# A change to a kernel

A Trainium2 kernel in raw Bass. Each change is traced through the code before it is run; then its result is given, and at the end why.

## The inputs

From the reference program:

~~~python
kernel_name = 'mk_conv_attn_hybrid_d2_conv_nchw256_r4_ddac19'
~~~

The reference program's inputs, by name, type and shape:

~~~text
x: float32 [4, 64, 56, 56]
L0_conv_w1c: float32 [32, 64]
L0_conv_b1c: float32 [32]
L0_conv_w2c: float32 [32, 64]
L0_conv_b2c: float32 [32]
L0_conv_w3c: float32 [64, 64]
L0_conv_b3c: float32 [64]
L0_conv_bn1_g: float32 [32]
L0_conv_bn1_b: float32 [32]
L0_conv_bn1_m: float32 [32]
L0_conv_bn1_v: float32 [32]
L0_conv_cw1: float32 [32, 32]
L0_conv_bn2_g: float32 [32]
L0_conv_bn2_b: float32 [32]
L0_conv_bn2_m: float32 [32]
L0_conv_bn2_v: float32 [32]
L0_conv_cw2: float32 [8, 32]
L0_conv_cw2_b: float32 [8]
L1_attn_att_w: float32 [192]
L1_attn_z_w: float32 [64, 128]
L1_attn_z_b: float32 [64]
L1_attn_r_w: float32 [64, 128]
L1_attn_r_b: float32 [64]
L1_attn_f_w: float32 [64, 128]
L1_attn_f_b: float32 [64]
L1_ffn_Wg: float32 [64, 8]
L1_ffn_bg: float32 [8]
L1_ffn_W1: float32 [8, 64, 256]
L1_ffn_b1: float32 [8, 256]
L1_ffn_W2: float32 [8, 256, 64]
L1_ffn_b2: float32 [8, 64]
~~~

## The kernel

This version passes the check below. Parts that the changes do not touch are left out, as marked.

~~~python
from contextlib import ExitStack
import numpy as np
import concourse.bass as bass
from concourse import mybir
F32 = mybir.dt.float32
F16 = mybir.dt.float16
ALU = mybir.AluOpType
ACT = mybir.ActivationFunctionType
AX = mybir.AxisListType
B, C, H, W = 4, 64, 56, 56
PIX = H * W
PAIRS = B // 2
# ... lines 13 to 18 left out
CH = ROWS * W
NCH = H // ROWS
# ... lines 21 to 30 left out
    at, out = 0, {}
# ... lines 32 to 42 left out
def conv_prepare(nc, x, consts, tok_c, cst, tok, x1, x2p, x3st, x3_dram, x3_sent):
    with ExitStack() as ctx:
        def sb(name, shape, dt=F32):
            return ctx.enter_context(nc.sbuf_tensor(name, shape, dt))
        def sem(name):
            return ctx.enter_context(nc.semaphore(name))
# ... lines 49 to 54 left out
        var = sb("cp_var", [128, PAIRS])
# ... lines 56 to 60 left out
        psx = ctx.enter_context(nc.psum_tensor("cp_psx", [128, 2, 4, BANK], F32))
# ... lines 62 to 80 left out
        def mat(name, i=0, n=128):
            a = CONV_COLS[name][0] + i * n
            return cst[:, a:a + n]
# ... lines 84 to 106 left out
                def link(ins):
                    n[0] += 1
                    ins.then_inc(dve, 1)
                    v.wait_ge(dve, n[0])
# ... lines 111 to 200 left out
def conv_main(nc, x, cst, front, win, x3_dram, x3_sent, conv_out, tres_in, last_in, early_added):
    with ExitStack() as ctx:
# ... lines 203 to 206 left out
        def sem(name):
            return ctx.enter_context(nc.semaphore(name))
        QCH = CH // NQ
        EXT = QCH // 2
        ND, RING = 3, 18
        diff = sb("cm_diff", [128, ND, NQ, CH])
        hid = sb("cm_hid", [128, 2, B, CH])
        lg = sb("cm_lg", [128, RING, CH])
# ... lines 215 to 254 left out
        def mat(name, n=128):
            a = CONV_COLS[name][0]
            return cst[:, a:a + n]
# ... lines 258 to 521 left out
TT = 128
NT = -(-PIX // TT)
LAST = PIX - (NT - 1) * TT
GROUP = 4
NG = -(-NT // GROUP)
E, HID = 8, 256
HT = E * HID // 128
EP = E // 2
# ... lines 530 to 536 left out
TVEC = {n: i for i, n in enumerate(["keep", "one", "wa", "wb", "wc", "bz", "br", "bf"])}
# ... lines 538 to 541 left out
def columns_of(k):
    return slice(k * CH, (k + 1) * CH) if isinstance(k, int) else bass.ds(k * CH, CH)
def tile_tokens(n):
    return TT if n < NT - 1 else LAST
def group_tiles(g):
    return range(GROUP * g, min(NT, GROUP * (g + 1)))
def attention(nc, tok, tres, xa, xhat, xT, xs, vh, vl, wa, attn, early_added, last_in, t1_dram, in_t, rden_dram):
    with ExitStack() as ctx:
# ... lines 550 to 553 left out
        def sem(name):
            return ctx.enter_context(nc.semaphore(name))
# ... lines 556 to 561 left out
        DP, DN = 16, CH // 16
# ... lines 563 to 571 left out
        halves = sb("at_halves", [DP, 2, DN])
        den = sb("at_den", [DP, DN])
        var = sb("at_var", [128, PAIRS, 2 * NT])
# ... lines 575 to 577 left out
        sq = flat[:, 0:NT * 128].rearrange("p (n c) -> p n c", c=128)
        hi = [attn[:, B - PAIRS + t, :].bitcast(F16)[:, 0:PIX] for t in range(PAIRS)]
        lo = [attn[:, B - PAIRS + t, :].bitcast(F16)[:, PIX:2 * PIX] for t in range(PAIRS)]
# ... lines 581 to 593 left out
        var_done = sem("at_var_done")
# ... lines 595 to 598 left out
        back_out = sem("at_back_out")
        hi_done = sem("at_hi_done")
        ready = sem("at_ready")
        chain = sem("at_chain")
        split = sem("at_split")
# ... lines 604 to 617 left out
        exp_done = sem("at_exp_done")
        sum_done = sem("at_sum_done")
# ... lines 620 to 626 left out
        def mat(name, i=0, n=128):
            a = TOK_COLS[name][0] + i * n
            return tok[:, a:a + n]
# ... lines 630 to 650 left out
        def back_bank(t, g):
            if t == 0:
                return ps_a if g % 2 else ps_m[:, RB - 1, :]
            return ps_s[:, 1, g % 2, :]
        def sum_rows(m):
            return slice(64, 128) if m % 2 == 0 else slice(0, 64)
        def group_rows(g):
            return tile_tokens(group_tiles(g)[-1])
# ... lines 659 to 663 left out
        with nc.Block() as block:
# ... lines 665 to 670 left out
                def stack(t):
                    sp.wait_ge(stored[t], 16)
                    sp.wait_ge(split, NG + t)
                    for i in range(2):
                        part = slice(64 * i, 64 * i + 64)
                        sp.dma_start(xs[0:64, 2 * t + i, :], hi[t][part, :]).then_inc(spread[2 * t + i], 16)
                        sp.dma_start(xs[64:128, 2 * t + i, :], lo[t][part, :]).then_inc(spread[2 * t + i], 16)
# ... lines 678 to 858 left out
            def _(act):
# ... lines 860 to 909 left out
                def first_half(t):
                    act.wait_ge(back_out, (t + 1) * NG)
                    act.activation(hi[t], xhat[:, t, :], ACT.Identity, bias=vec("one"),
                                   scale=vec("keep")).then_inc(hi_done, 1)
# ... lines 914 to 923 left out
            def _(v):
                n = [0]
                def link(ins):
                    n[0] += 1
                    ins.then_inc(chain, 1)
                    v.wait_ge(chain, n[0])
# ... lines 930 to 936 left out
                def by_row(tile, g):
                    tiles = group_tiles(g)
                    return tile[0:group_rows(g), tiles[0]:tiles[-1] + 1, :].rearrange("p n (i c) -> p (n i) c", i=2)
                def add(t):
# ... lines 941 to 954 left out
                def lower(g):
                    at = group_columns(g)
                    v.wait_ge(hi_done, g + 1)
                    v.scalar_tensor_tensor(out=lo[0][:, at], in0=back_bank(0, g)[:, 0:at.stop - at.start],
                                           scalar=vec("keep"), in1=hi[0][:, at], op0=ALU.mult,
                                           op1=ALU.subtract).then_inc(split, 1)
                def second_half(t):
                    v.wait_ge(hi_done, NG + t)
                    v.scalar_tensor_tensor(out=lo[t], in0=xhat[:, t, :], scalar=vec("keep"), in1=hi[t],
                                           op0=ALU.mult, op1=ALU.subtract).then_inc(split, 1)
# ... lines 965 to 974 left out
                for i in range(2):
                    part = slice(64 * i, 64 * i + 64)
# ... lines 977 to 980 left out
                for i in range(2):
                    part = slice(64 * i, 64 * i + 64)
                    v.tensor_copy(proj[part, i, 63:64], vec("wa")[part])
# ... lines 984 to 1002 left out
                def invert(n):
# ... lines 1004 to 1006 left out
                    v.reciprocal(den[:, :], den[:, :]).then_inc(inverted, 1)
                def body(b, q, i, par):
                    step = (b, q) if isinstance(q, int) else None
                    for e in range(RO):
                        if b < B:
                            v.wait_ge(rough_done, i * RO + e + 1)
                            v.tensor_reduce(mpart[:, e // NCH, e % NCH:e % NCH + 1], ps_m[0:NORM, e % RB, 0:CH],
                                            AX.X, ALU.max).then_inc(rough_max, 1)
# ... lines 1015 to 1027 left out
                    if b < B:
                        v.wait_ge(rough_max, i * RO + RO)
                        v.tensor_reduce(mtop[:, :], mpart[:, :, :], AX.X, ALU.max).then_inc(top_done, 1)
# ... lines 1031 to 1040 left out
def gates_and_experts(nc, tok, ffn_c, wa, xhat, xT, attn, tres, in_t, t1_dram, out):
    with ExitStack() as ctx:
        def sb(name, shape, dt=F32):
            return ctx.enter_context(nc.sbuf_tensor(name, shape, dt))
        def sem(name):
            return ctx.enter_context(nc.semaphore(name))
        R = NT * 2
        NHB = 8
# ... lines 1049 to 1056 stand in the diff
        wt = sb("wt", [128, PAIRS, PIX], F16)
        hb = sb("ge_hb", [128, 2])
        var = sb("ge_var", [128, R])
        rstd = sb("ge_rstd", [128, R])
        mhalf = sb("ge_mhalf", [128, R])
        lg = sb("ge_lg", [128, R, E])
        eq = sb("ge_eq", [128, R, E])
        one1 = sb("ge_one1", [128, R, E])
        best = sb("ge_best", [128, 4, R])
        hid = sb("ge_hid", [128, NHB, CH])
        wide = sb("ge_wide", [128, CH])
        part = sb("ge_part", [128, EP, CH])
# ... lines 1069 to 1083 stand in the diff
            return hidden_banks(b, k)[j % len(hidden_banks(b, k))]
        def back_bank(t, g):
            return ps[:, 4] if t == 0 else ps_n[:, 0]
# ... lines 1087 to 1091 left out
        tanh_done = sem("ge_tanh_done")
        used = sem("ge_used")
        dve = sem("ge_dve")
        wt_zero = sem("ge_wt_zero")
# ... lines 1096 to 1099 left out
        var_done = sem("ge_var_done")
        rstd_done = sem("ge_rstd_done")
        normed = sem("ge_normed")
        back = sem("ge_back")
        back_out = sem("ge_back_out")
        hi_done = sem("ge_hi_done")
        split = sem("ge_split")
# ... lines 1107 to 1113 stand in the diff
        w_out = sem("ge_w_out")
        h_done = sem("ge_h_done")
# ... lines 1116 to 1119 left out
        part_done = sem("ge_part_done")
        sum_done = sem("ge_sum_done")
        total_done = sem("ge_total_done")
        res_done = sem("ge_res_done")
        sent = sem("ge_sent")
        def mat(name, i=0, n=128):
            cols, tile = (FFN_COLS, ffn) if name in FFN_COLS else (TOK_COLS, tok)
            a = cols[name][0] + i * n
            return tile[:, a:a + n]
        def vec(name):
            a = TOK_COLS["tvec"][0] + TVEC[name]
            return tok[:, a:a + 1]
        def group_rows(g):
            return tile_tokens(group_tiles(g)[-1])
        def rows_of(g):
            return slice(2 * GROUP * g, min(R, 2 * GROUP * (g + 1)))
        def tokens_of(g):
            tiles = group_tiles(g)
            return tiles[0] * TT, sum(tile_tokens(n) for n in tiles)
# ... lines 1139 to 1147 stand in the diff
                        k = pair * 2 + i
                        body(b, k, b * NCH + k, (b, pair * 2 + i - 1))
        with nc.Block() as block:
            @block.sync
# ... lines 1152 to 1164 stand in the diff
                                 tres[64 * i:64 * i + 64, b // 2, columns_of(k)]).then_inc(sent, 16)
                units(sp, body)
                sp.wait_ge(sent, 16 * UNITS)
            @block.tensor
# ... lines 1169 to 1179 stand in the diff
                def gate_sums(n):
                    (t, k), j = divmod(n // 3, NCH), n % 3
                    pe.wait_ge(input_done, n + 1)
# ... lines 1183 to 1189 stand in the diff
                def turn(t, g):
                    at, n = tokens_of(g)
                    pe.wait_ge(used, t * NCH + min(NCH, -(-(at + n) // CH)))
# ... lines 1193 to 1199 stand in the diff
                                        tres[:, t, n * TT:n * TT + w], mat("centre"), start=True, stop=True)
# ... lines 1201 to 1207 stand in the diff
                        ins = pe.transpose(back_bank(t, g)[:, (n % GROUP) * TT:(n % GROUP) * TT + w],
                                           xT[0:w, t, n, :], mat("ident")[0:w, 0:w])
                    ins.then_inc(back, 1)
                def logits(t, g):
                    pe.wait_ge(back_out, t * NG + g + 1)
# ... lines 1213 to 1219 left out
                def turn_weights(t, g):
                    pe.wait_ge(w_done, t + 1)
                    if g >= 2:
                        pe.wait_ge(w_out, t * NG + g - 1)
                    for n in group_tiles(g):
                        w = tile_tokens(n)
                        ins = pe.transpose(ps_n[0:16, g % 2, n % GROUP * TT:n % GROUP * TT + w],
# ... lines 1227 to 1258 stand in the diff
                    ep = j // HP2
                    n, a, h = order(ep)[j % HP2]
                    if j % HP2 == 0 and (before or ep >= 2):
                        pe.wait_ge(part_done, u * EP + ep - 1)
                    pe.wait_ge(gelu_done, u * HT + j + 1)
                    ins = pe.matmul(ps_o[64 * a:64 * a + 64, ep % 2, 0:CH], mat("w2", n, C), hid[:, j % NHB, :],
                                    start=(h == 0), stop=(h == 1), tile_position=(0, 64 * a))
# ... lines 1266 to 1271 stand in the diff
                    pe.matmul(ps_w[:, 0:CH], spread16[:, s * 128:(s + 1) * 128], wt[:, b // 2, columns_of(k)],
                              start=True, stop=True).then_inc(wide_done, 1)
                def body(b, k, u, before):
# ... lines 1275 to 1281 stand in the diff
                        for h, w in enumerate((w1h, w1l)):
# ... lines 1283 to 1292 stand in the diff
                        for j in group:
# ... lines 1294 to 1303 left out
                        if HP2 + 2 in group and before:
# ... lines 1305 to 1311 stand in the diff
                    pe.matmul(ps_t[64 * i:64 * i + 64, 0:CH], mat("fold", 0, C), total[:, 1, :], start=True,
# ... lines 1313 to 1319 stand in the diff
                    outer(j, UNITS - 1, True)
                fold(B - 1, UNITS - 1)
            @block.scalar
            def _(act):
# ... lines 1324 to 1332 stand in the diff
                    tiles = group_tiles(g)
                    w = group_rows(g)
                    here = slice(tiles[0], tiles[-1] + 1)
                    bank = ps_n[0:w, g % 2, 0:128 * len(tiles)]
                    act.wait_ge(turned, t * NG + g + 1)
                    act.copy(xT[0:w, t, here, :].rearrange("p n c -> p (n c)"), bank)
                    act.activation(sq[t][0:w, here, :].rearrange("p n c -> p (n c)"), bank,
                                   ACT.Square).then_inc(turned_out, 1)
                def turn_back_out(t, g):
# ... lines 1342 to 1387 stand in the diff
                    for j in range(HT):
                        n = order(j // HP2)[j % HP2][0]
                        act.wait_ge(h_done, u * HT + j + 1)
                        if before or j >= NHB:
                            act.wait_ge(o_done, u * EP + j // HP2 - 1)
# ... lines 1393 to 1400 stand in the diff
                n_dve = [0]
                def link(ins):
                    n_dve[0] += 1
                    ins.then_inc(dve, 1)
                    v.wait_ge(dve, n_dve[0])
# ... lines 1406 to 1412 stand in the diff
                    link(v.scalar_tensor_tensor(out=f, in0=f, scalar=1.0, in1=z, op0=ALU.add, op1=ALU.mult))
                    link(v.tensor_tensor(r, r, f, ALU.add))
                    v.scalar_tensor_tensor(out=tres[:, t, at], in0=r, scalar=0.5, in1=tres[:, t, at],
                                           op0=ALU.mult, op1=ALU.add).then_inc(used, 1)
                def by_row(tile, g):
                    tiles = group_tiles(g)
                    return tile[0:group_rows(g), tiles[0]:tiles[-1] + 1, :].rearrange("p n (i c) -> p (n i) c", i=2)
                def variance(t, g):
                    w = group_rows(g)
                    v.wait_ge(turned_out, t * NG + g + 1)
                    link(v.tensor_reduce(var[0:w, rows_of(g)], by_row(sq[t], g), AX.X, ALU.add))
                    v.tensor_scalar(var[0:w, rows_of(g)], var[0:w, rows_of(g)], 1.0 / C, EPS, ALU.mult,
                                    ALU.add).then_inc(var_done, 1)
                def normalize(t, g):
                    at = by_row(xT[:, t, :, :], g)
# ... lines 1428 to 1436 stand in the diff
                        p = TT if a == 0 else LAST
                        bg = mat("bg", 0, 2 * E)[0:p].unsqueeze(1).broadcast_to([p, w - a, 2 * E])
                        ins = v.tensor_tensor(lg[0:p, 2 * a:2 * w, :].rearrange("p (n i) e -> p n (i e)", i=2),
                                              logit_bank(t)[0:p, 16 * a:16 * w].rearrange("p (n c) -> p n c", c=16),
                                              bg, ALU.add)
# ... lines 1442 to 1466 stand in the diff
                def weights_out(t, g):
                    at, n = tokens_of(g)
                    v.wait_ge(w_half, t * NG + g + 1)
                    v.tensor_tensor(wt[32:48, t, at:at + n], ps_n[0:16, g % 2, 0:n], wt[0:16, t, at:at + n],
                                    ALU.subtract).then_inc(w_out, 1)
# ... lines 1472 to 1517 stand in the diff
                        if before or ep >= 1:
                            v.wait_ge(part_done, u * EP + ep)
                        v.tensor_copy(wide[:, :], ps_w[:, 0:CH]).then_inc(wide_out, 1)
                        v.wait_ge(o_done, u * EP + ep + 1)
                        v.wait_ge(wide_out, u * EP + ep + 1)
                        if ep == 1 and before:
                            residual(*before, u - 1)
                        if before:
                            v.wait_ge(sum_done, u * 3)
# ... lines 1527 to 1534 stand in the diff
                    v.wait_ge(total_done, u + 1)
                    v.tensor_tensor(at, at, ps_t[64 * i:64 * i + 64, 0:CH], ALU.add).then_inc(res_done, 1)
# ... lines 1537 to 1539 left out
            def _(pool):
                def root(t, g):
                    w = group_rows(g)
# ... lines 1543 to 1578 stand in the diff
    tok = np.zeros((128, TOK_N), f)
# ... lines 1580 to 1582 left out
        at = cols[name][0] + i * a.shape[1]
# ... lines 1584 to 1621 left out
    v[:, TVEC["wa"]] = np.tile(a[:C], 2)
# ... lines 1623 to 1628 left out
def build(nc, x, conv_c, tok_c, ffn_c, out):
# ... lines 1630 to 1633 left out
    with ExitStack() as whole:
# ... lines 1635 to 1641 left out
        wa = sb("wa", [128, 3 * C])
# ... lines 1643 to 1655 left out
        xhat = second_window(win)
        with nc.sbuf_tensor("attn", [128, B, PIX], F32) as attn:
# ... lines 1658 to 1666 left out
        at = CONV_COLS[name][0] + i * a.shape[1]
# ... lines 1668 to 1723 left out
~~~

## The check

Each version is built for the chip and then run in the instruction-level simulator with its race detector on. The run must end, and the outputs must be finite and agree with the reference within bounds. A version can fail by a data race, a semaphore race, a deadlock, NaN or inf, wrong values, a read of memory that it has not written, or a refusal by the build. The simulator fills memory that was never written with NaN and refuses most reads of bytes that still belong to an earlier tile. The race detector takes semaphore waits and drains, with what follows from them, as order. Queue order serves between TensorE's matmuls and transposes, except in the row-tile case below; on another engine it does not order a compute instruction's write after an earlier compute instruction's read, whatever the distance. It also counts as data races, when nothing orders them, two engines on one PSUM bank and 32-partition quadrant, reads included; two matmuls from different row tiles of one tiling mode into one bank and quadrant; and two Pool instructions in which different Q7 cores both read or both write the same 16 partitions, the cores being counted from each operand's start partition. A wait on an engine's compute instruction covers its earlier compute instructions. Most reads of SBUF or PSUM bytes last written under another tensor's name are refused, padding included.

## Change 1, to the kernel above

~~~diff
--- before.py
+++ after.py
@@ -1049,8 +1049,11 @@
         NB = PAIRS * NCH
         UNITS = B * NCH
         HP2 = HT // EP
-        WIDE_AT = 5
-        TURN_D, BACK_D = 2, 5
+        HALF = 4 * GROUP * TT
+        EARLY, SECOND_AT, WIDE_AT = 2, 6, 12
+        PLAIN = NCH + EARLY
+        TURN_D, BACK_D = 3, 6
+        FRONT = NG + BACK_D + 1
         ffn = sb("ffn", [128, FFN_N])
         w1h = sb("w1h", [128, E * HID], F16)
         w1l = sb("w1l", [128, E * HID], F16)
@@ -1069,15 +1072,27 @@
         total = sb("ge_total", [128, 2, CH])
         spread16 = sb("ge_spread16", [128, 2 * EP * 128], F16)
         ps = ctx.enter_context(nc.psum_tensor("ge_ps", [128, 8, BANK], F32))
-        g3 = hid[:, 0:6, :].rearrange("p (g j) n -> p g j n", j=3)
         own = [attn[:, 2 * t:2 * t + 2, :].rearrange("p b n -> p (b n)") for t in range(PAIRS)]
+        spent = own[0][:, PIX:PIX + 6 * CH].rearrange("p (j n) -> p j n", n=CH)
         sq = [own[t][:, 0:NT * 128].rearrange("p (n c) -> p n c", c=128) for t in range(PAIRS)]
         own16 = [own[t].bitcast(F16).rearrange("p (b n) -> p b n", b=4) for t in range(PAIRS)]
         hi = [own16[t][:, 2, :] for t in range(PAIRS)]
         lo = [own16[t][:, 3, :] for t in range(PAIRS)]
         ps_o, ps_w, ps_t, ps_n = ps[:, 2:4], ps[:, 4], ps[:, 5], ps[:, 6:8]
         def narrow(b, k):
-            return b == 0 and k < WIDE_AT
+            return b < 2 and b * NCH + k < WIDE_AT
+        def gate_tile(t, k, j):
+            if t == 0:
+                return hid[:, 3 * (k % 2) + j, :]
+            if k == 0:
+                return part[:, j, :]
+            if k == 1:
+                return total[:, j - 1, :] if j else part[:, EP - 1, :]
+            return spent[:, 3 * (k % 2) + j, :]
+        def gate_bank(n):
+            return ps[:, n % 4] if n < 3 * PLAIN else ps_n[:, n % 2]
+        def cut(p):
+            return slice(0, HALF) if p == 0 else slice(HALF, PIX)
         def hidden_banks(b, k):
             return (0, 1) if narrow(b, k) else (0, 1, 6, 7)
         def hidden_bank(b, k, j):
@@ -1107,7 +1122,7 @@
         stacked = [sem(f"ge_stacked{t}") for t in range(PAIRS)]
         logits_done = sem("ge_logits_done")
         diff_done = sem("ge_diff_done")
-        exp_done = sem("ge_exp_done")
+        share_done = sem("ge_share_done")
         w_done = sem("ge_w_done")
         w_turned = sem("ge_w_turned")
         w_half = sem("ge_w_half")
@@ -1139,9 +1154,9 @@
         def order(ep):
             return [((2 * ep + a) * 2 + h, a, h) for h in range(2) for a in range(2)]
         def units(eng, body):
-            for k in range(NCH):
-                body(0, k, k, (0, k - 1) if k else None)
-            for b in range(1, B):
+            for u in range(2 * NCH):
+                body(*divmod(u, NCH), u, divmod(u - 1, NCH) if u else None)
+            for b in range(2, B):
                 body(b, 0, b * NCH, (b - 1, NCH - 1))
                 with eng.Fori(0, NCH // 2) as pair:
                     for i in (1, 2):
@@ -1152,13 +1167,19 @@
             def _(sp):
                 sp.dma_start(ffn[:, :], ffn_c).then_inc(ffn_in, 16)
                 sp.dma_start(tres[:, 1, :], t1_dram[1]).then_inc(in_t[1], 16)
-                for t in range(PAIRS):
-                    sp.wait_ge(split, t + 1)
+                def stack(t, p):
+                    sp.wait_ge(split, t * NG + (4 if p == 0 else NG))
+                    at = cut(p)
                     for i in range(2):
                         part_i = slice(64 * i, 64 * i + 64)
-                        sp.dma_start(own16[t][0:64, i, :], hi[t][part_i, :]).then_inc(stacked[t], 16)
-                        sp.dma_start(own16[t][64:128, i, :], lo[t][part_i, :]).then_inc(stacked[t], 16)
+                        sp.dma_start(own16[t][0:64, i, at], hi[t][part_i, at]).then_inc(stacked[t], 16)
+                        sp.dma_start(own16[t][64:128, i, at], lo[t][part_i, at]).then_inc(stacked[t], 16)
+                for p in range(2):
+                    stack(0, p)
                 def body(b, k, u, before):
+                    if (b, k) == (1, NCH - 1):
+                        for p in range(2):
+                            stack(1, p)
                     sp.wait_ge(res_done, u + 1)
                     i = b % 2
                     sp.dma_start(bass.AP(tensor=out.tensor, offset=b * C * PIX + k * CH, ap=[[PIX, C], [1, CH]]),
@@ -1169,11 +1190,15 @@
             def _(pe):
                 def gate_input(n):
                     (t, k), j = divmod(n // 3, NCH), n % 3
-                    if n >= 4:
+                    if n >= 3 * PLAIN + 2:
+                        pe.wait_ge(tanh_done, n - 1)
+                    elif n == 3 * PLAIN:
+                        pe.wait_ge(w_out, NG)
+                    elif n >= 4 and n < 3 * PLAIN:
                         pe.wait_ge(tanh_done, n - 3)
                     for i in range(2):
                         part = slice(64 * i, 64 * i + 64)
-                        ins = pe.matmul(ps[part, n % 4, 0:CH], mat("wx", 2 * j + i, C)[part, :],
+                        ins = pe.matmul(gate_bank(n)[part, 0:CH], mat("wx", 2 * j + i, C)[part, :],
                                         xhat[part, t, columns_of(k)], start=True, stop=False,
                                         tile_position=(64 * i, 64 * i))
                     ins.then_inc(input_done, 1)
@@ -1183,7 +1208,7 @@
                     for i in range(2):
                         part = slice(64 * i, 64 * i + 64)
                         other = slice(64 - 64 * i, 128 - 64 * i)
-                        ins = pe.matmul(ps[part, n % 4, 0:CH], wa[other, j * C:(j + 1) * C],
+                        ins = pe.matmul(gate_bank(n)[part, 0:CH], wa[other, j * C:(j + 1) * C],
                                         attn[other, 2 * t + 1, columns_of(k)], start=False, stop=True,
                                         tile_position=(64 - 64 * i, 64 * i))
                     ins.then_inc(gate_done, 1)
@@ -1193,7 +1218,7 @@
                     if g >= 2:
                         pe.wait_ge(turned_out, t * NG + g - 1)
                     elif t > 0:
-                        pe.wait_ge(w_out, t * NG)
+                        pe.wait_ge(tanh_done, 3 * NB)
                     for n in group_tiles(g):
                         w = tile_tokens(n)
                         ins = pe.matmul(ps_n[0:w, g % 2, (n % GROUP) * 128:(n % GROUP) * 128 + 128],
@@ -1201,7 +1226,9 @@
                     ins.then_inc(turned, 1)
                 def turn_back(t, g):
                     pe.wait_ge(normed, t * NG + g + 1)
-                    if g >= 1:
+                    if g >= 1 and t == 0:
+                        pe.wait_ge(split, g)
+                    elif g >= 1:
                         pe.wait_ge(back_out, t * NG + g)
                     for n in group_tiles(g):
                         w = tile_tokens(n)
@@ -1227,32 +1254,41 @@
                                            lg[0:w, 2 * n:2 * n + 2, :].rearrange("p r e -> p (r e)"),
                                            mat("ident")[0:w, 0:w])
                     ins.then_inc(w_turned, 1)
-                for i in range(NB):
-                    for n in range(3 * i, 3 * i + 3):
-                        gate_input(n)
-                        if n >= 1:
-                            gate_sums(n - 1)
-                    if i == NB - 1:
-                        gate_sums(3 * NB - 1)
+                for i in range(FRONT):
+                    if i < PLAIN:
+                        for n in range(3 * i, 3 * i + 3):
+                            gate_input(n)
+                            if n > 3 * i:
+                                gate_sums(n - 1)
+                        gate_sums(3 * i + 2)
                     if 0 <= i - TURN_D < NG:
                         turn(0, i - TURN_D)
                     if 0 <= i - BACK_D < NG:
                         turn_back(0, i - BACK_D)
                     if i == BACK_D + 1:
                         pe.wait_ge(ffn_in, 16)
-                    if 0 <= i - BACK_D - 1 < NG:
+                    if i > BACK_D:
                         logits(0, i - BACK_D - 1)
-                for g in range(NG):
-                    turn_weights(0, g)
-                def aside(k, j):
-                    if k == 0 and j % 2 == 0 and j // 2 < NG:
+                def aside(u, j):
+                    for at, groups in (((0, 0), (0, 1)), ((0, 2), (2, 3)), ((0, 6), (4, 5)), ((0, 10), (6,))):
+                        if (u, j) == at:
+                            for g in groups:
+                                turn_weights(0, g)
+                    if 1 <= u <= NCH - EARLY and j in (0, 4, 8, 12):
+                        n = 3 * (PLAIN + u - 1) + j // 4
+                        if j < 12:
+                            gate_input(n)
+                        if j > 0:
+                            gate_sums(n - 1)
+                    if u == SECOND_AT and j % 2 == 0 and j // 2 < NG:
                         turn(1, j // 2)
-                    if k == 2 and j % 2 == 0 and j // 2 < NG:
+                    if u == SECOND_AT + 2 and j % 2 == 0 and j // 2 < NG:
                         turn_back(1, j // 2)
-                    if k == 2 and j % 2 == 1 and j >= 3:
+                    if u == SECOND_AT + 2 and j % 2 == 1 and j >= 3:
                         logits(1, (j - 3) // 2)
-                    for at, groups in (((3, 14), (0, 1)), ((4, 2), (2, 3)), ((4, 6), (4, 5)), ((4, 10), (6,))):
-                        if (k, j) == at:
+                    for at, groups in (((SECOND_AT + 4, 6), (0, 1)), ((SECOND_AT + 4, 10), (2, 3)),
+                                       ((SECOND_AT + 4, 14), (4, 5)), ((SECOND_AT + 5, 2), (6,))):
+                        if (u, j) == at:
                             for g in groups:
                                 turn_weights(1, g)
                 def outer(j, u, before):
@@ -1266,6 +1302,8 @@
                     if j % HP2 == HP2 - 1:
                         ins.then_inc(o_done, 1)
                 def weights(b, k, u, ep):
+                    if b == 0 and ep == 0:
+                        pe.wait_ge(w_out, min(NG, (columns_of(k).stop - 1) // (GROUP * TT) + 1))
                     if ep >= 1 or not (isinstance(u, int) and u == 0):
                         pe.wait_ge(wide_out, u * EP + ep)
                     s = (b % 2) * EP + ep
@@ -1275,7 +1313,7 @@
                     def hidden(j):
                         n = order(j // HP2)[j % HP2][0]
                         behind = len(hidden_banks(b, k))
-                        if b == 0 and k == WIDE_AT and j < 4:
+                        if isinstance(u, int) and u == WIDE_AT and j < 4:
                             behind = 2
                         if before or j >= behind:
                             pe.wait_ge(gelu_done, u * HT + j - behind + 1)
@@ -1283,10 +1321,12 @@
                             ins = pe.matmul(ps[:, hidden_bank(b, k, j), 0:CH], w[:, n * 128:(n + 1) * 128],
                                             own16[b // 2][:, b % 2, columns_of(k)], start=(h == 0), stop=(h == 1))
                         ins.then_inc(h_done, 1)
-                    if b % 2 == 0 and isinstance(k, int) and k == 0:
-                        pe.wait_ge(stacked[b // 2], 64)
-                    if b == 0 and k in (0, WIDE_AT):
-                        pe.wait_ge(w_out, NG if k == 0 else 2 * NG)
+                    if b == 0 and k in (0, 4):
+                        pe.wait_ge(stacked[0], 64 if k == 0 else 128)
+                    if b == 2 and isinstance(k, int):
+                        pe.wait_ge(stacked[1], 128)
+                    if isinstance(u, int) and u == WIDE_AT:
+                        pe.wait_ge(w_out, 2 * NG)
                     size = 2 if narrow(b, k) else HP2
                     for first in range(0, HT, size):
                         group = range(first, first + size)
@@ -1305,7 +1345,7 @@
                             fold(before[0], u - 1)
                         if narrow(b, k):
                             for j in group:
-                                aside(k, j)
+                                aside(u, j)
                 def fold(b, u):
                     i = b % 2
                     pe.wait_ge(sum_done, u * 3 + 3)
@@ -1313,7 +1353,7 @@
                               stop=True, tile_position=(0, 64 * i)).then_inc(total_done, 1)
                 pe.wait_ge(cast, 2)
                 pe.wait_ge(w1l_done, 1)
-                pe.wait_ge(tanh_done, 3 * NB)
+                pe.wait_ge(tanh_done, 3 * PLAIN)
                 units(pe, body)
                 weights(B - 1, NCH - 1, UNITS - 1, EP - 1)
                 for j in range(HT - HP2, HT):
@@ -1324,9 +1364,11 @@
                 def tanh(t, k, j):
                     g = t * NCH + k
                     act.wait_ge(gate_done, 3 * g + j + 1)
-                    if j == 0 and g >= 2:
+                    if j == 0 and (2 <= g < NCH or k >= EARLY + 2):
                         act.wait_ge(used, g - 1)
-                    act.activation(g3[:, g % 2, j, :], ps[:, (3 * g + j) % 4, 0:CH], ACT.Tanh,
+                    elif j == 0 and t == 1 and k == EARLY:
+                        act.wait_ge(stacked[0], 128)
+                    act.activation(gate_tile(t, k, j), gate_bank(3 * g + j)[:, 0:CH], ACT.Tanh,
                                    bias=vec("bz") if j == 0 else hb[:, j - 1:j],
                                    scale=1.0 if j == 0 else 0.5).then_inc(tanh_done, 1)
                 def turn_out(t, g):
@@ -1342,46 +1384,47 @@
                     at, n = tokens_of(g)
                     act.wait_ge(back, t * NG + g + 1)
                     act.copy(xhat[:, t, at:at + n], back_bank(t, g)[:, 0:n]).then_inc(back_out, 1)
-                def first_half(t):
-                    act.wait_ge(back_out, (t + 1) * NG)
-                    act.copy(hi[t], xhat[:, t, :]).then_inc(hi_done, 1)
-                def weight_exp(t):
+                    if t == 0:
+                        act.copy(hi[t][:, at:at + n], back_bank(t, g)[:, 0:n]).then_inc(hi_done, 1)
+                def share(t):
                     act.wait_ge(diff_done, t + 1)
-                    act.activation(best[:, 2, :], best[:, 1, :], ACT.Exp).then_inc(exp_done, 1)
+                    act.activation(best[:, 2, :], best[:, 1, :], ACT.Tanh, scale=0.5).then_inc(share_done, 1)
                 def weights_half(t, g):
                     at, n = tokens_of(g)
                     act.wait_ge(w_turned, t * NG + g + 1)
                     act.copy(wt[0:16, t, at:at + n], ps_n[0:16, g % 2, 0:n]).then_inc(w_half, 1)
                 act.wait_ge(dve, 1)
-                for i in range(NB):
-                    for j in range(3):
-                        tanh(*divmod(i, NCH), j)
+                for i in range(FRONT):
+                    if i < PLAIN:
+                        for j in range(3):
+                            tanh(*divmod(i, NCH), j)
                     if 0 <= i - TURN_D < NG:
                         turn_out(0, i - TURN_D)
                     if 0 <= i - BACK_D < NG:
                         turn_back_out(0, i - BACK_D)
-                    if i == 3:
+                    if i == 4:
                         act.wait_ge(ffn_in, 16)
                         act.copy(w1h[:, :], mat("w1", 0, E * HID)).then_inc(cast, 1)
-                    if i == 4:
+                    if i == 5:
                         act.copy(spread16[:, :], mat("spread", 0, 2 * EP * 128)).then_inc(cast, 1)
-                    if i == BACK_D + NG:
-                        first_half(0)
-                weight_exp(0)
+                share(0)
                 act.wait_ge(wt_zero, 2)
-                for g in range(NG):
-                    weights_half(0, g)
-                def aside(k, j):
-                    if k == 0 and j % 2 == 1 and j // 2 < NG:
+                def aside(u, j):
+                    for at, groups in (((0, 1), (0, 1)), ((0, 3), (2, 3)), ((0, 7), (4, 5)), ((0, 11), (6,))):
+                        if (u, j) == at:
+                            for g in groups:
+                                weights_half(0, g)
+                    if 1 <= u <= NCH - EARLY and j in (5, 9, 13):
+                        tanh(1, EARLY + u - 1, (j - 5) // 4)
+                    if u == SECOND_AT and j % 2 == 1 and j // 2 < NG:
                         turn_out(1, j // 2)
-                    if k == 2 and j % 2 == 1 and j // 2 < NG:
+                    if u == SECOND_AT + 2 and j % 2 == 1 and j // 2 < NG:
                         turn_back_out(1, j // 2)
-                    if (k, j) == (3, 1):
-                        first_half(1)
-                    if (k, j) == (3, 11):
-                        weight_exp(1)
-                    for at, groups in (((3, 15), (0, 1)), ((4, 3), (2, 3)), ((4, 7), (4, 5)), ((4, 11), (6,))):
-                        if (k, j) == at:
+                    if (u, j) == (SECOND_AT + 4, 5):
+                        share(1)
+                    for at, groups in (((SECOND_AT + 4, 7), (0, 1)), ((SECOND_AT + 4, 11), (2, 3)),
+                                       ((SECOND_AT + 4, 15), (4, 5)), ((SECOND_AT + 5, 3), (6,))):
+                        if (u, j) == at:
                             for g in groups:
                                 weights_half(1, g)
                 def body(b, k, u, before):
@@ -1393,8 +1436,8 @@
                         act.activation(hid[:, j % NHB, :], ps[:, hidden_bank(b, k, j), 0:CH], ACT.Gelu,
                                        bias=mat("b1", n, 1)).then_inc(gelu_done, 1)
                         if narrow(b, k):
-                            aside(k, j)
-                act.wait_ge(used, NB)
+                            aside(u, j)
+                act.wait_ge(used, NCH)
                 units(act, body)
             @block.vector
             def _(v):
@@ -1406,7 +1449,7 @@
                 def residual_of_gates(t, k):
                     g = t * NCH + k
                     at = columns_of(k)
-                    z, r, f = (g3[:, g % 2, j, :] for j in range(3))
+                    z, r, f = (gate_tile(t, k, j) for j in range(3))
                     v.wait_ge(in_t[t], 16)
                     v.wait_ge(tanh_done, 3 * (g + 1))
                     v.scalar_tensor_tensor(out=r, in0=r, scalar=1.0, in1=xhat[:, t, at], op0=ALU.add, op1=ALU.mult)
@@ -1428,9 +1471,11 @@
                     v.wait_ge(rstd_done, t * NG + g + 1)
                     v.tensor_tensor(at, at, rstd[0:group_rows(g), rows_of(g)].unsqueeze(2).broadcast_to(list(at.shape)),
                                     ALU.mult).then_inc(normed, 1)
-                def second_half(t):
-                    v.wait_ge(hi_done, t + 1)
-                    v.tensor_tensor(lo[t], xhat[:, t, :], hi[t], ALU.subtract).then_inc(split, 1)
+                def lower(g):
+                    at, n = tokens_of(g)
+                    v.wait_ge(hi_done, g + 1)
+                    v.tensor_tensor(lo[0][:, at:at + n], back_bank(0, g)[:, 0:n], hi[0][:, at:at + n],
+                                    ALU.subtract).then_inc(split, 1)
                 def biased(t):
                     v.wait_ge(logits_done, (t + 1) * NG)
                     for a, w in ((0, NT - 1), (NT - 1, NT)):
@@ -1442,25 +1487,24 @@
                     link(ins)
                 def wide_best(i):
                     return best[:, i, :].unsqueeze(2).broadcast_to([128, R, E])
-                def largest(i, out):
+                def largest(i):
+                    link(v.tensor_reduce(best[:, i, :], lg[:, :, :], AX.X, ALU.max))
+                def ranked(i):
                     rank = mat("rank", 0, E).unsqueeze(1).broadcast_to([128, R, E])
-                    link(v.tensor_reduce(best[:, i, :], lg[:, :, :], AX.X, ALU.max))
                     link(v.tensor_tensor(eq[:, :, :], lg[:, :, :], wide_best(i), ALU.is_equal))
                     link(v.tensor_tensor(eq[:, :, :], eq[:, :, :], rank, ALU.mult))
                     link(v.tensor_reduce(best[:, 3, :], eq[:, :, :], AX.X, ALU.max))
-                    link(v.tensor_tensor(out, eq[:, :, :], wide_best(3), ALU.is_equal))
                 def first_expert():
-                    largest(0, one1[:, :, :])
+                    link(v.tensor_tensor(one1[:, :, :], eq[:, :, :], wide_best(3), ALU.is_equal))
                     link(v.scalar_tensor_tensor(out=lg[:, :, :], in0=one1[:, :, :], scalar=-3.0e38, in1=lg[:, :, :],
                                                 op0=ALU.mult, op1=ALU.add))
                 def second_expert():
-                    largest(1, eq[:, :, :])
+                    link(v.tensor_tensor(eq[:, :, :], eq[:, :, :], wide_best(3), ALU.is_equal))
                     v.tensor_tensor(best[:, 1, :], best[:, 1, :], best[:, 0, :], ALU.subtract).then_inc(diff_done, 1)
                 def weights(t):
-                    v.wait_ge(exp_done, t + 1)
-                    link(v.tensor_scalar(best[:, 3, :], best[:, 2, :], 1.0, None, ALU.add))
-                    link(v.reciprocal(best[:, 0, :], best[:, 3, :]))
-                    link(v.tensor_tensor(best[:, 1, :], best[:, 2, :], best[:, 0, :], ALU.mult))
+                    v.wait_ge(share_done, t + 1)
+                    v.tensor_scalar(best[:, 0, :], best[:, 2, :], -0.5, 0.5, ALU.mult, ALU.add)
+                    link(v.tensor_scalar(best[:, 1, :], best[:, 2, :], 0.5, 0.5, ALU.mult, ALU.add))
                     v.tensor_tensor(one1[:, :, :], one1[:, :, :], wide_best(0), ALU.mult)
                     link(v.tensor_tensor(eq[:, :, :], eq[:, :, :], wide_best(1), ALU.mult))
                     v.tensor_tensor(lg[:, :, :], one1[:, :, :], eq[:, :, :], ALU.add).then_inc(w_done, 1)
@@ -1472,46 +1516,65 @@
                 a = TOK_COLS["tvec"][0] + TVEC["br"]
                 link(v.tensor_scalar(hb[:, :], tok[:, a:a + 2], 0.5, None, ALU.mult))
                 v.memset(lg[:, :, :], 0.0)
-                for i in range(NB):
-                    residual_of_gates(*divmod(i, NCH))
+                for i in range(FRONT):
+                    if i > BACK_D:
+                        lower(i - BACK_D - 1)
+                    if i < NCH:
+                        residual_of_gates(0, i)
                     if 0 <= i - TURN_D < NG:
                         variance(0, i - TURN_D)
                     if 0 <= i - TURN_D - 1 < NG:
                         normalize(0, i - TURN_D - 1)
-                    if i == 5:
+                    if i == BACK_D + 1:
                         v.wait_ge(cast, 1)
                         v.tensor_tensor(w1l[:, :], mat("w1", 0, E * HID), w1h[:, :], ALU.subtract).then_inc(w1l_done, 1)
-                    if i == BACK_D + NG:
-                        biased(0)
-                        first_expert()
+                biased(0)
+                largest(0)
+                ranked(0)
+                first_expert()
+                largest(1)
+                ranked(1)
                 second_expert()
                 weights(0)
                 v.wait_ge(wt_zero, 2)
-                for g in range(NG):
-                    weights_out(0, g)
-                def aside(k, ep):
-                    for at, groups in (((0, 1), (0, 1)), ((0, 2), (2, 3)), ((0, 3), (4, 5)), ((1, 0), (6,))):
-                        if (k, ep) == at:
+                residual_of_gates(1, 0)
+                weights_out(0, 0)
+                weights_out(0, 1)
+                residual_of_gates(1, 1)
+                def aside(u, ep):
+                    for at, groups in (((0, 0), (2, 3)), ((0, 1), (4, 5)), ((0, 2), (6,))):
+                        if (u, ep) == at:
+                            for g in groups:
+                                weights_out(0, g)
+                    if 2 <= u <= NCH - EARLY + 1 and ep == 0:
+                        residual_of_gates(1, EARLY + u - 2)
+                    n = SECOND_AT
+                    for at, groups in (((n, 1), (0, 1)), ((n, 2), (2, 3)), ((n, 3), (4, 5)), ((n + 1, 0), (6,))):
+                        if (u, ep) == at:
                             for g in groups:
                                 variance(1, g)
-                    for at, groups in (((1, 0), (0, 1)), ((1, 1), (2, 3)), ((1, 2), (4, 5)), ((1, 3), (6,))):
-                        if (k, ep) == at:
+                    for at, groups in (((n + 1, 0), (0, 1)), ((n + 1, 1), (2, 3)), ((n + 1, 2), (4, 5)), ((n + 1, 3), (6,))):
+                        if (u, ep) == at:
                             for g in groups:
                                 normalize(1, g)
-                    if (k, ep) == (2, 3):
+                    if (u, ep) == (n + 2, 3):
                         biased(1)
-                    if (k, ep) == (3, 0):
+                        largest(0)
+                    if (u, ep) == (n + 3, 0):
+                        ranked(0)
+                    if (u, ep) == (n + 3, 1):
                         first_expert()
-                    if (k, ep) == (3, 1):
+                        largest(1)
+                    if (u, ep) == (n + 3, 2):
+                        ranked(1)
+                    if (u, ep) == (n + 3, 3):
                         second_expert()
-                    if (k, ep) == (3, 2):
+                    if (u, ep) == (n + 4, 0):
                         weights(1)
-                    for at, groups in (((3, 3), (0, 1)), ((4, 0), (2, 3)), ((4, 1), (4, 5)), ((4, 2), (6,))):
-                        if (k, ep) == at:
+                    for at, groups in (((n + 4, 1), (0, 1)), ((n + 4, 2), (2, 3)), ((n + 4, 3), (4, 5)), ((n + 5, 0), (6,))):
+                        if (u, ep) == at:
                             for g in groups:
                                 weights_out(1, g)
-                    if (k, ep) == (5, 0):
-                        second_half(1)
                 def body(b, k, u, before):
                     for ep in range(EP):
                         v.wait_ge(wide_done, u * EP + ep + 1)
@@ -1527,8 +1590,8 @@
                         v.scalar_tensor_tensor(out=part[:, ep, :], in0=ps_o[:, ep % 2, 0:CH], scalar=mat("b2", ep, 1),
                                                in1=wide[:, :], op0=ALU.add,
                                                op1=ALU.mult).then_inc(part_done, 1)
-                        if b == 0:
-                            aside(k, ep)
+                        if narrow(b, k):
+                            aside(u, ep)
                 def residual(b, k, u):
                     i = b % 2
                     at = tres[64 * i:64 * i + 64, b // 2, columns_of(k)]
@@ -1543,36 +1606,39 @@
                     pool.wait_ge(var_done, t * NG + g + 1)
                     pool.tensor_tensor(rstd[0:w, rows_of(g)], var[0:w, rows_of(g)], mhalf[0:w, rows_of(g)],
                                        ALU.pow).then_inc(rstd_done, 1)
+                def halves(g):
+                    at, n = tokens_of(g)
+                    pool.wait_ge(back_out, NG + g + 1)
+                    pool.tensor_copy(hi[1][:, at:at + n], xhat[:, 1, at:at + n]).then_inc(hi_done, 1)
+                    pool.wait_ge(hi_done, NG + g + 1)
+                    pool.tensor_tensor(lo[1][:, at:at + n], xhat[:, 1, at:at + n], hi[1][:, at:at + n],
+                                       ALU.subtract).then_inc(split, 1)
+                def aside(u, n):
+                    if u == SECOND_AT:
+                        root(1, 2 * n)
+                        root(1, 2 * n + 1)
+                    if (u, n) == (SECOND_AT + 1, 0):
+                        root(1, NG - 1)
+                    if SECOND_AT + 3 <= u and 3 * (u - SECOND_AT - 3) + n < NG:
+                        halves(3 * (u - SECOND_AT - 3) + n)
+                pool.wait_ge(dve, 1)
                 pool.memset(mhalf[:, :], -0.5).then_inc(wt_zero, 1)
-                pool.wait_ge(wt_zero, 1)
+                pool.memset(wt[:, :, :].rearrange("p t n -> p (t n)").bitcast(F32), 0.0).then_inc(wt_zero, 1)
+                pool.wait_ge(wt_zero, 2)
                 for g in range(NG):
                     root(0, g)
-                pool.memset(wt[:, :, :], 0.0).then_inc(wt_zero, 1)
-                pool.wait_ge(wt_zero, 2)
-                pool.wait_ge(hi_done, 1)
-                pool.tensor_tensor(lo[0], xhat[:, 0, :], hi[0], ALU.subtract).then_inc(split, 1)
                 def body(b, k, u, before):
-                    if b == 0 and k == 1:
-                        root(1, NG - 1)
-                    pool.wait_ge(part_done, u * EP + 2)
-                    pool.tensor_tensor(total[:, 0, :], part[:, 0, :], part[:, 1, :], ALU.add).then_inc(sum_done, 1)
-                    if b == 0 and k == 0:
-                        root(1, 0)
-                        root(1, 1)
-                    pool.wait_ge(part_done, u * EP + 3)
-                    pool.wait_ge(sum_done, u * 3 + 1)
-                    pool.tensor_tensor(total[:, 0, :], total[:, 0, :], part[:, 2, :], ALU.add).then_inc(sum_done, 1)
-                    if b == 0 and k == 0:
-                        root(1, 2)
-                        root(1, 3)
-                    pool.wait_ge(part_done, u * EP + 4)
-                    pool.wait_ge(sum_done, u * 3 + 2)
-                    if before:
-                        pool.wait_ge(total_done, u)
-                    pool.tensor_tensor(total[:, 1, :], total[:, 0, :], part[:, 3, :], ALU.add).then_inc(sum_done, 1)
-                    if b == 0 and k == 0:
-                        root(1, 4)
-                        root(1, 5)
+                    for n in range(3):
+                        pool.wait_ge(part_done, u * EP + n + 2)
+                        if n == 2 and before:
+                            pool.wait_ge(total_done, u)
+                        if n > 0:
+                            pool.wait_ge(sum_done, u * 3 + n)
+                        out = total[:, n // 2, :]
+                        pool.tensor_tensor(out, part[:, 0, :] if n == 0 else total[:, 0, :], part[:, n + 1, :],
+                                           ALU.add).then_inc(sum_done, 1)
+                        if narrow(b, k):
+                            aside(u, n)
                 units(pool, body)
 def token_constants(w):
     f = np.float32
~~~

### Trace

1. Hunks in order.
   - Constants: WIDE_AT 12, EARLY 2, SECOND_AT 6, PLAIN, HALF, TURN_D 3, BACK_D 6, FRONT.
   - Tiles: `g3` gives way to `gate_tile` over hid, part, total and `spent`; `gate_bank` and `cut` are new; `narrow` covers u < 12.
   - Semaphore `exp_done` becomes `share_done`; `units` is static for b < 2.
   - SP: `stack(t, p)` sends the halves in two pieces on `stacked[t]`.
   - PE: gate waits, `turn`, `turn_back`, the front loop, `aside`, `weights`, and waits on `stacked`.
   - ACT: tanh waits, `hi` written per group straight from bank 4, `share`, a new `aside`.
   - DVE: `lower`, split ranking, tanh-form weights, `aside`.
   - Pool: wt zeroed as F32, `halves`, `aside`, a looped body.

2. Constants. `units` reaches k = 2*(NCH//2), so NCH is odd: 7, giving CH = 448. PIX = 3136, NT = 25, LAST = 64, NG = 7, HT = 16, EP = 4, HP2 = 4. Hence PLAIN = 9, FRONT = 14, HALF = 2048, UNITS = 28.

3. Do the late gates collide in banks 6 and 7? `n = 3 * (PLAIN + u - 1) + j // 4` gives 27..29 at u = 1 and 39..41 at u = 5. Gate 27 waits `w_out` 7, so both banks have been evacuated. Gate 28 follows on the same queue. Gate 29 waits `tanh_done` 28, which frees bank 7 from gate 27. `gate_sums` keeps its wait on `input_done`, which orders the two row tiles of one bank. `turn(1, 0)` waits `tanh_done` 42. This closes.

4. Does bank 4 meet two engines at once? ACT copies it twice and raises `hi_done`. `lower(g)` waits `hi_done` g+1 before DVE reads it, and `turn_back(0, g)` waits `split` g, so lower(g-1) has finished. ps_w in the same bank first follows `w_out` 1, which DVE raises after all of its `lower` calls. Closed.

5. Can the asides deadlock? At u = 0, PE turns groups 0,1 at j = 0, ACT halves them at j = 1, and DVE writes them out before its units. Groups 2,3 at j = 2 need `w_out` 2, which is met there. Groups 4,5 at j = 6 need `w_out` 4 from DVE's (0, 0). That needs `o_done` 1; the exact `outer` placement is left out, but the closing weights(EP-1) and outer(HT-HP2..) show a lag of HP2. A middle trip at u = 10 has the same spacing, with `w_out` 8 and 9 from DVE's (10, 1). The last is u = 11, then `w_out` 14 at u = 12. No cycle appears in the printed lines.

6. Is `spent` free when tanh(1, 2, 0) writes it? `spent` is fp32 columns 3136 to 5823 of own[0], which is where hi[0] and lo[0] lie. The tanh waits `stacked[0]` 128, the full total of eight DMAs of 16, so every read of them has landed. k = 3 uses the other half after that same wait; k >= 4 waits `used`. Closed.

7. Is `hi[0]` intact when it is stacked? `sq[0]` is own[0] columns 0..3199, since NT * 128 = 3200, while `hi[0]` starts at fp32 column 3136. They share 64 fp32 columns, which are fp16 columns 0..127 of hi[0]. ACT writes hi group 0 at i = 6, then at i = 9 `turn_out(0, 6)` writes `sq[t][0:w, here, :]` with w = 64 and tile 24: columns 3072..3199. So hi[0][0:64, 0:128] is overwritten with fp32 squares. The accesses are ordered: lower(0) raises split 1, PE waits for it in turn_back(0, 1) at i = 7, and turn(0, 6) comes later at i = 9. It is therefore a corruption rather than a race. The low halves of fp32 squares, read as fp16, include all-ones exponents, so NaN or inf may follow once these bytes reach the matmuls.

8. Does `stacked[0]` at 64 identify the first piece? SP runs `for p in range(2): stack(0, p)`. Piece 0 waits `split` 4 and issues four DMAs, each `.then_inc(stacked[t], 16)`: 64. Piece 1 waits `split` 7 and issues four more on the same semaphore: 128. Between the pieces SP does not wait on `stacked[0]`. PE has `pe.wait_ge(stacked[0], 64 if k == 0 else 128)`.

9. Could something else order piece 0's completion before piece 1's issue? `split` 5..7 comes from `lower(4)` to `lower(6)`, which depend on `hi_done`, which depends on `back`, and none of these wait for a DMA of piece 0. PE's own wait at 64 sits in unit 0, after the whole front loop, so it holds back no `split`. All eight DMAs may be in flight together. The Trainium skill's page on DMA bandwidth and descriptors states that completion is not FIFO per issuing engine, and that two DMAs in flight on one semaphore can fill the count early. The 64 can thus be met by increments of piece 1 while columns 0..447 from piece 0 are still landing. The old form had four DMAs and one wait at their total. This stays open, and it is a wait that different increments can meet.

10. Do the other split waits share the fault? `stacked[1]` is awaited only at 128, its total. `hi_done` counts 1..7 on ACT and 8..14 on Pool: Pool's first `halves` waits `back_out` 8, a later ACT instruction than all seven hi copies, so those are ordered. `split` passes from DVE to Pool the same way: Pool's start needs back_out from PE turn_back(1, 0), behind waits on DVE work that follows lower(6).

11. Pool's new tiles: wt is memset as F32 over 2 * 3136 fp16 elements, an even count, before ACT waits `wt_zero` 2. `halves` reads SBUF only and waits on its own `hi_done` before subtracting. `total_done` u is awaited before total[:, 1] is rewritten. Closed.

12. Forecast. Two faults stand. The wait at 64 on `stacked[0]` comes first: it is PE's gate into unit 0, ahead of the matmul that would consume the overwritten hi[0] bytes, and no schedule supplies the missing order. The overwritten hi[0] would show afterwards as NaN or inf, or wrong values. The expected first report is a semaphore race on `stacked[0]`, with NaN as the runner-up.

Verdict before the run: it fails with a semaphore race (chance of passing: 4 in 100).

### Result

The version produced NaN or inf.

~~~text
NonfiniteError: attn has 130 nan elements, 0.09918212890625%
~~~

## Trying a fix

Step 7. The 130 NaN are 0.0992% of 131072 = 64 x 2048 elements, one piece-0 DMA out of `hi[0]`; 4096 low halves at 1 in 32 predict 128. Tile 24's squares need a spent slot. Steps 8 and 9's wait is mended too.

~~~diff
--- before.py
+++ after.py
@@ -1079,4 +1079,8 @@
         hi = [own16[t][:, 2, :] for t in range(PAIRS)]
         lo = [own16[t][:, 3, :] for t in range(PAIRS)]
+        def squares(t, g):
+            tiles = group_tiles(g)
+            a = 0 if t == 0 and g == NG - 1 else tiles[0]
+            return sq[t][0:tile_tokens(tiles[-1]), a:a + len(tiles), :]
         ps_o, ps_w, ps_t, ps_n = ps[:, 2:4], ps[:, 4], ps[:, 5], ps[:, 6:8]
         def narrow(b, k):
@@ -1175,6 +1179,7 @@
                         sp.dma_start(own16[t][0:64, i, at], hi[t][part_i, at]).then_inc(stacked[t], 16)
                         sp.dma_start(own16[t][64:128, i, at], lo[t][part_i, at]).then_inc(stacked[t], 16)
-                for p in range(2):
-                    stack(0, p)
+                stack(0, 0)
+                sp.wait_ge(stacked[0], 64)
+                stack(0, 1)
                 def body(b, k, u, before):
                     if (b, k) == (1, NCH - 1):
@@ -1379,5 +1384,5 @@
                     act.wait_ge(turned, t * NG + g + 1)
                     act.copy(xT[0:w, t, here, :].rearrange("p n c -> p (n c)"), bank)
-                    act.activation(sq[t][0:w, here, :].rearrange("p n c -> p (n c)"), bank,
+                    act.activation(squares(t, g).rearrange("p n c -> p (n c)"), bank,
                                    ACT.Square).then_inc(turned_out, 1)
                 def turn_back_out(t, g):
@@ -1464,5 +1469,6 @@
                     w = group_rows(g)
                     v.wait_ge(turned_out, t * NG + g + 1)
-                    link(v.tensor_reduce(var[0:w, rows_of(g)], by_row(sq[t], g), AX.X, ALU.add))
+                    link(v.tensor_reduce(var[0:w, rows_of(g)],
+                                         squares(t, g).rearrange("p n (i c) -> p (n i) c", i=2), AX.X, ALU.add))
                     v.tensor_scalar(var[0:w, rows_of(g)], var[0:w, rows_of(g)], 1.0 / C, EPS, ALU.mult,
                                     ALU.add).then_inc(var_done, 1)
~~~

Tile 24 of pair 0 now reuses slot 0. ACT's wait on `back` 1 at i = 6 already follows `variance(0, 0)` through `normed` 1, and `split` 4 follows `variance(0, 6)`, so stacking still comes after the last read. SP's wait puts piece 1's increments after the counted 64 and needs nothing but piece 0. Left-out lines or a later race in the reordered units remain the main risk; passing is more likely than not. Chance of passing: 77 in 100.

The patched version passed the check.

The run confirms that the non-finite read of `attn` is gone; the patched version was not run on a chip. Tile 24's slot change cures the overlap. SP's wait removes the unordered increments, but no run tested it alone, and it gives up the overlap of pair 0's two pieces; a semaphore per piece would keep that. Pair 1 keeps tile 24's old place safely, because Pool's `halves` follow `variance(1, 6)`.

## Why change 1 failed

Two views of one buffer may share bytes only while no write of those bytes through one comes between a write of them through the other and the last read of what it wrote. The overlap is in the code's own layout, so a chip (not run) would also stack squares for `hi`. Before the change, `first_half(0)` wrote `hi[0]` at i = 12, after the last squares at i = 8.

The trace in hindsight. Step 7 had the overlap, but closed with "once these bytes reach the matmuls", and step 12 ranked `stacked[0]` first because it gates unit 0. That took the matmul as the first reader. SP's `dma_start(own16[t][0:64, i, at], hi[t][part_i, at])` reads the same bytes earlier, and it is issued before any increment that PE's wait at 64 can count.

Steps 8 and 9 stand as reasoning: piece 1's increments were ordered neither after PE's wait nor after the increments that it counted. The failing run stopped before it could report this. In the patched version SP waits for 64 on `stacked[0]` between the pieces, which orders piece 1's increments after the counted ones.

To carry over. When a change moves a write into a shared buffer earlier, list the other views of those bytes, and the reads and writes through them that now come later, with the columns of each. When ranking two faults, find the first instruction that reads the bad bytes, DMAs included.
